# A change to a kernel

A Trainium2 kernel in raw Bass. Each change is traced through the code before it is run; then its result is given, and at the end why.

## The inputs

From the reference program:

~~~python
kernel_name = 'mk_dlrm_tower_d1_rec_r8_7ca2cd'
~~~

The reference program's inputs, by name, type and shape:

~~~text
dense_ctx: float32 [512, 16]
ids: int32 [512, 24]
tbl_0: float32 [1000, 16]
tbl_1: float32 [1000, 16]
tbl_2: float32 [1000, 16]
tbl_3: float32 [1000, 16]
tbl_4: float32 [125000, 16]
tbl_5: float32 [1250, 16]
tbl_6: float32 [1000, 16]
tbl_7: float32 [1000, 16]
tbl_8: float32 [1250, 16]
tbl_9: float32 [1250, 16]
tbl_10: float32 [1000, 16]
tbl_11: float32 [12500, 16]
tbl_12: float32 [12500, 16]
tbl_13: float32 [125000, 16]
tbl_14: float32 [1000, 16]
tbl_15: float32 [1000, 16]
tbl_16: float32 [12500, 16]
tbl_17: float32 [12500, 16]
tbl_18: float32 [1000, 16]
tbl_19: float32 [1000, 16]
tbl_20: float32 [125000, 16]
tbl_21: float32 [12500, 16]
tbl_22: float32 [1250, 16]
tbl_23: float32 [125000, 16]
W_top1: float32 [208, 512]
b_top1: float32 [512]
W_top2: float32 [512, 256]
b_top2: float32 [256]
W_top3: float32 [256, 1]
L0_rec_W0: float32 [576, 64]
L0_rec_W1: float32 [1536, 64]
L0_rec_W2: float32 [1536, 64]
~~~

## The kernel

This version passes the check below.

~~~python
from contextlib import ExitStack
import numpy as np
import concourse.bass as bass
from concourse import mybir
B, F, D = 512, 24, 16
H = 64
SIZES = [16] * 2 + [32] * 15
UNITS = len(SIZES)
STARTS = [sum(SIZES[:u]) for u in range(UNITS)]
LAST = UNITS - 1
ACT_STORES = {0: 2, 1: 3, 2: 4}
FIRST_STORES = 2
OWN_STORES = FIRST_STORES + len(ACT_STORES)
LATE = 2
UB = max(SIZES)
NS = UB // 2 * D
NU = 2 * NS
U, V, I, J = 8, 16, 3, 4
ROW = UB * I * D
COLS = B * F // 128
AXB, RXB, XCB = 4, 3, 6
GB = 8
FH = F // 2
GC = (FH + 1) * GB
M1, M2 = 512, 256
Q1, Q2 = M1 // 128, M2 // 128
BODY = STARTS[LAST]
def dlrm_tower(nc, table, ids, dense_t, w0a, w0b, w1, w2, wt1, bt1, wt2, bt2, wt3,
               sel, eye, mask, x0_rows, out):
    f32, i32 = mybir.dt.float32, mybir.dt.int32
    ALU, ACT, AX = mybir.AluOpType, mybir.ActivationFunctionType, mybir.AxisListType
    def products(u, jj, i):
        return 6 * u + 3 * jj + i + 1
    with ExitStack() as ctx:
        def sb(name, shape, dt=f32):
            return ctx.enter_context(nc.sbuf_tensor(name, shape, dt))
        def psum(name, shape):
            return ctx.enter_context(nc.psum_tensor(name, shape, f32))
        def sem(name):
            return ctx.enter_context(nc.semaphore(name))
        ids_sb = sb("ids_sb", [128, 2, COLS], i32)
        idx_sb = sb("idx_sb", [128, COLS], i32)
        w0a_sb = sb("w0a_sb", [128, I, H])
        w0b_sb = sb("w0b_sb", [128, I, H])
        w0_sb = sb("w0_sb", [128, I, H])
        w1_sb = sb("w1_sb", [128, I, J, H])
        w2_sb = sb("w2_sb", [128, FH, H])
        wt1a_sb = sb("wt1a_sb", [128, M1])
        wt1b_sb = sb("wt1b_sb", [H + D, M1])
        wt2_sb = sb("wt2_sb", [128, Q1, M2])
        wt3_sb = sb("wt3_sb", [128, Q2])
        bt1_sb = sb("bt1_sb", [128, Q1])
        bt2_sb = sb("bt2_sb", [128, Q2])
        sel_sb = sb("sel_sb", [128, J, 128])
        eye_sb = sb("eye_sb", [128, 128])
        mask_sb = sb("mask_sb", [128, GB])
        emb = sb("emb", [128, COLS, D])
        ax = sb("ax", [128, AXB, ROW])
        rx = sb("rx", [128, RXB, ROW])
        x0c = sb("x0c", [U * 4, XCB, GB, I, D])
        x0i = sb("x0i", [U * 4, I, GB, D])
        z1 = sb("z1", [128, 2, I, NU])
        x1_sb = sb("x1_sb", [128, 2, NS])
        z2 = sb("z2", [128, 2, 2, I, 2 * NU])
        x2_sb = sb("x2_sb", [128, NS])
        x2t = sb("x2t", [128, 2, 128])
        bd = sb("bd", [128, 2, 4, 2, FH + 1, GB])
        g_sb = sb("g_sb", [128, FH + 1, B])
        s1 = sb("s1", [128, B // 2])
        in_a = sb("in_a", [128, B])
        in_b = sb("in_b", [H + D, B])
        h1 = z2[:, 0, 0, 0:2].rearrange("p i n -> p (i n)").rearrange("p (q b) -> p q b", q=Q1)
        h2 = z2[:, 0, 0, 2].rearrange("p (q b) -> p q b", q=Q2)
        y_sb = sb("y_sb", [1, B])
        ring = psum("ring", [128, 4, 512])
        x1_ps = psum("x1_ps", [128, 512])
        x2_ps = psum("x2_ps", [128, 512])
        ps6 = psum("ps6", [128, 512])
        ps7 = psum("ps7", [128, 512])
        ids_in, mask_in, w0_in, consts_in, w1_in, w_in = (
            sem("ids_in"), sem("mask_in"), sem("w0_in"), sem("consts_in"), sem("w1_in"), sem("w_in"))
        idx_ready = sem("idx_ready")
        gathered = [sem("gathered_%d" % u) for u in range(UNITS)]
        stored = [sem("stored_%d" % u) for u in range(UNITS)]
        ax_in = [sem("ax_in_%d" % b) for b in range(AXB)]
        rx_in = [sem("rx_in_%d" % b) for b in range(RXB)]
        x0c_in = [sem("x0c_in_%d" % b) for b in range(XCB)]
        w0_ready = sem("w0_ready")
        z1_done, l1_done, x1_copied, s1_done = sem("z1_done"), sem("l1_done"), sem("x1_copied"), sem("s1_done")
        rep_done, z2_done, l2_done, x2_copied = sem("rep_done"), sem("z2_done"), sem("l2_done"), sem("x2_copied")
        x0_sorted, x0_turned, x2_turned, x2t_copied, bd_done = (
            sem("x0_sorted"), sem("x0_turned"), sem("x2_turned"), sem("x2t_copied"), sem("bd_done"))
        g_done, g_copied = sem("g_done"), sem("g_copied")
        in_ready_v = sem("in_ready_v")
        z3_done, z3_ready_v, z3_ready_a = sem("z3_done"), sem("z3_ready_v"), sem("z3_ready_a")
        h1_done, h1_ready_v, h1_ready_a = sem("h1_done"), sem("h1_ready_v"), sem("h1_ready_a")
        h2_done, h2_ready_v, h2_ready_a = sem("h2_done"), sem("h2_ready_v"), sem("h2_ready_a")
        y_done, y_ready, y_out = sem("y_done"), sem("y_ready"), sem("y_out")
        block = ctx.enter_context(nc.Block())
        def rows_of(u):
            m = SIZES[u] * I * D
            return x0_rows[u][0:V * m].rearrange("(v m) -> v m", m=m)
        def store(eng, u):
            n = SIZES[u]
            eng.wait_ge(gathered[u], 16 * I * n // 16)
            first = STARTS[u] * F // 128
            src = emb[:, first:first + I * n // 16].rearrange("p (h i) d -> p h (i d)", i=I)
            dst = rows_of(u).rearrange("(c h a) (b n) -> c (a b) h n", c=2, h=n // 16, b=n)
            eng.dma_start(dst[0], src).then_inc(stored[u], 16)
            eng.dma_start(dst[1][:, :, 0:2 * D], src[:, :, D:3 * D]).then_inc(stored[u], 16)
            eng.dma_start(dst[1][:, :, 2 * D:3 * D], src[:, :, 0:D]).then_inc(stored[u], 16)
        @block.sync
        def _(sp):
            def load(u):
                m = SIZES[u] * I * D
                rows = rows_of(u)
                sp.wait_ge(stored[u], 48)
                if u >= RXB:
                    sp.wait_ge(z1_done, u - RXB + 1)
                src = rows.rearrange("v (a n) -> v a n", a=1).to_broadcast([V, U, m])
                sp.dma_start(rx[:, u % RXB, 0:m], src).then_inc(rx_in[u % RXB], 16)
                if u >= AXB:
                    sp.wait_ge(z2_done, products(u - AXB, 1, I - 1))
                src = rows[0:U].rearrange("(a u) n -> a u n", a=1).to_broadcast([V, U, m])
                sp.dma_start(ax[:, u % AXB, 0:m], src).then_inc(ax_in[u % AXB], 16)
                if u >= XCB:
                    sp.wait_ge(x0_sorted, u - XCB + 1)
                q = SIZES[u] // GB
                sp.dma_start(x0c[0:q * U, u % XCB].rearrange("p b i d -> p (b i d)"),
                             rows[0:U].rearrange("u (q n) -> q u n", q=q)).then_inc(x0c_in[u % XCB], 16)
            sp.dma_start(ids_sb[:], ids).then_inc(ids_in, 16)
            sp.dma_start(w0a_sb[:], w0a).then_inc(w0_in, 16)
            sp.dma_start(w0b_sb[:], w0b).then_inc(w0_in, 16)
            sp.dma_start(mask_sb[:], mask).then_inc(mask_in, 16)
            sp.dma_start(sel_sb[:], sel).then_inc(consts_in, 16)
            sp.dma_start(eye_sb[:], eye).then_inc(consts_in, 16)
            sp.dma_start(w1_sb[:], w1).then_inc(w1_in, 16)
            for u in range(OWN_STORES):
                load(u)
            store(sp, OWN_STORES)
            for u in range(OWN_STORES, UNITS):
                if u + 1 < UNITS:
                    store(sp, u + 1)
                load(u)
            for dst, src in ((w2_sb, w2), (wt1a_sb, wt1[0:128]), (wt1b_sb, wt1[128:2 * H + H + D]),
                             (wt2_sb, wt2), (wt3_sb, wt3), (bt1_sb, bt1), (bt2_sb, bt2)):
                sp.dma_start(dst[:], src).then_inc(w_in, 16)
            sp.dma_start(in_b[H:H + D], dense_t).then_inc(w_in, 16)
            sp.wait_ge(y_ready, 2)
            sp.dma_start(out, y_sb[:]).then_inc(y_out, 16)
            sp.wait_ge(y_out, 16)
        @block.gpsimd
        def _(pool):
            pool.wait_ge(idx_ready, 1)
            for u in range(UNITS):
                first = STARTS[u] * F // 128
                for g in range(first, first + I * SIZES[u] // 16):
                    nc.gpsimd.indirect_dma_start(
                        out=emb[:, g, :], out_offset=None, in_=table[:, :],
                        in_offset=bass.IndirectOffsetOnAxis(ap=idx_sb[:, g:g + 1], axis=0),
                    ).then_inc(gathered[u], 16)
        @block.vector
        def _(dve):
            def layer1(u):
                n = SIZES[u]
                m = n * I * D
                dve.wait_ge(rx_in[u % RXB], 16 * (u // RXB + 1))
                dve.wait_ge(ax_in[u % AXB], 16 * (u // AXB + 1))
                if u >= 2:
                    dve.wait_ge(l1_done, u - 1)
                nc.vector.tensor_tensor(z1[:, u % 2, :, 0:n * D].rearrange("p i (b d) -> p i b d", d=D),
                                        ax[:, u % AXB, 0:m].rearrange("p (b i d) -> p i b d", i=I, d=D),
                                        rx[:, u % RXB, 0:m].rearrange("p (b i d) -> p i b d", i=I, d=D),
                                        ALU.mult).then_inc(z1_done, 1)
            def layer2(u, jj):
                n = SIZES[u]
                dve.wait_ge(rep_done, 2 * u + jj + 1)
                if jj == 0 and u >= 2:
                    dve.wait_ge(l2_done, u - 1)
                for i in range(I):
                    left = ax[:, u % AXB, 0:n * I * D].rearrange("p (b i d) -> p i b d", i=I, d=D)[:, i]
                    left = left.rearrange("p (a b) d -> p a b d", a=1).to_broadcast([128, 2, n, D])
                    nc.vector.tensor_tensor(
                        z2[:, u % 2, jj, i, 0:2 * n * D].rearrange("p (e s n) -> p e s n", e=2, s=2),
                        ring[:, 2 * jj:2 * jj + 2, 0:n * D].rearrange("p s (e n) -> p e s n", e=2),
                        left, ALU.mult).then_inc(z2_done, 1)
            def s1_by_sample(first, end):
                n = SIZES[first]
                at = slice(STARTS[first], STARTS[end - 1] + n)
                half = slice(at.start // 2, at.stop // 2)
                for s in range(2):
                    cp = nc.vector.tensor_copy(
                        in_a[0:H, at].rearrange("p (u s b) -> p u s b", s=2, b=n // 2)[:, :, s],
                        s1[s * H:(s + 1) * H, half].rearrange("p (u b) -> p u b", b=n // 2))
                return cp
            dve.wait_ge(ids_in, 16)
            nc.vector.tensor_tensor(idx_sb[:], ids_sb[:, 0], ids_sb[:, 1], ALU.add).then_inc(idx_ready, 1)
            dve.wait_ge(w0_in, 32)
            nc.vector.tensor_tensor(w0_sb[:], w0a_sb[:], w0b_sb[:], ALU.add).then_inc(w0_ready, 1)
            layer1(0)
            for u in range(UNITS):
                n = SIZES[u]
                layer2(u, 0)
                if LATE <= u < LAST:
                    layer1(u + 1)
                if u == LAST:
                    dve.wait_ge(s1_done, LAST)
                    s1_by_sample(0, SIZES.count(SIZES[0]))
                    s1_by_sample(SIZES.count(SIZES[0]), LAST)
                layer2(u, 1)
                if u < LATE:
                    layer1(u + 1)
                dve.wait_ge(x1_copied, u + 1)
                nc.vector.reduce_sum(s1[:, STARTS[u] // 2:(STARTS[u] + n) // 2],
                                     x1_sb[:, u % 2, 0:n // 2 * D].rearrange("p (b d) -> p b d", d=D), AX.X)\
                    .then_inc(s1_done, 1)
            for first, end, units in ((0, BODY, LAST), (BODY, B, UNITS)):
                dve.wait_ge(g_copied, units)
                nc.vector.tensor_copy(in_a[H:2 * H, first:end], g_sb[H:2 * H, FH, first:end]).then_inc(in_ready_v, 1)
                if first == 0:
                    dve.wait_ge(s1_done, UNITS)
                    s1_by_sample(LAST, UNITS)
            dve.wait_ge(z3_done, 1)
            nc.vector.tensor_copy(in_b[0:H, B // 2:B], x2_ps[H:2 * H, 0:B // 2]).then_inc(z3_ready_v, 1)
            for q in range(1, Q1, 2):
                dve.wait_ge(h1_done, q + 1)
                nc.vector.tensor_scalar(h1[:, q], ring[:, q], bt1_sb[:, q:q + 1], 0.0,
                                        ALU.add, ALU.max).then_inc(h1_ready_v, 1)
            dve.wait_ge(h2_done, 2)
            for c in range(2):
                at = slice(c * B // 2, (c + 1) * B // 2)
                nc.vector.tensor_scalar(h2[:, 1, at], x2_ps[:, at], bt2_sb[:, 1:2], 0.0, ALU.add, ALU.max)\
                    .then_inc(h2_ready_v, 1)
            for c, bank in enumerate((ps6, ps7)):
                dve.wait_ge(y_done, c + 1)
                nc.vector.tensor_copy(y_sb[:, c * B // 2:(c + 1) * B // 2], bank[c * H:c * H + 1, 0:B // 2])\
                    .then_inc(y_ready, 1)
        @block.tensor
        def _(pe):
            def main1(u):
                ns = SIZES[u] // 2 * D
                pe.wait_ge(z1_done, u + 1)
                if u >= 1:
                    pe.wait_ge(x1_copied, u)
                for i in range(I):
                    for s in range(2):
                        mm = nc.tensor.matmul(x1_ps[s * H:(s + 1) * H, 0:ns], w0_sb[:, i],
                                              z1[:, u % 2, i, s * ns:(s + 1) * ns], start=(i == 0), stop=(i == I - 1))
                mm.then_inc(l1_done, 1)
            def replicate(u, jj):
                ns = SIZES[u] // 2 * D
                pe.wait_ge(x1_copied, u + 1)
                if u >= 1:
                    pe.wait_ge(z2_done, products(u - 1, jj, I - 1))
                for e in range(2):
                    for s in range(2):
                        at = slice(s * H, (s + 1) * H)
                        mm = nc.tensor.matmul(ring[:, 2 * jj + s, e * ns:(e + 1) * ns], sel_sb[at, 2 * jj + e],
                                              x1_sb[at, u % 2, 0:ns], start=True, stop=True)
                mm.then_inc(rep_done, 1)
            def main2(u, jj):
                ns = SIZES[u] // 2 * D
                if jj == 0 and u >= 1:
                    pe.wait_ge(x2_copied, u)
                for i in range(I):
                    pe.wait_ge(z2_done, products(u, jj, i))
                    for e in range(2):
                        for s in range(2):
                            at = slice((2 * e + s) * ns, (2 * e + s + 1) * ns)
                            mm = nc.tensor.matmul(x2_ps[s * H:(s + 1) * H, 0:ns], w1_sb[:, i, 2 * jj + e],
                                                  z2[:, u % 2, jj, i, at], start=(jj == 0 and i == 0 and e == 0),
                                                  stop=(jj == 1 and i == I - 1 and e == 1))
                if jj == 1:
                    mm.then_inc(l2_done, 1)
            def x0_by_column(u):
                q = SIZES[u] // GB
                pe.wait_ge(x0_sorted, u + 1)
                if u >= 1:
                    pe.wait_ge(bd_done, u)
                for i in range(I):
                    mm = nc.tensor.matmul(ps6[:, 256 + i * 32:256 + i * 32 + q * U], x0i[0:q * U, i].rearrange("p b d -> p (b d)"),
                                          eye_sb[0:q * U, 0:q * U], start=True, stop=True)
                mm.then_inc(x0_turned, 1)
            def x2_by_column(u):
                pe.wait_ge(x2_copied, u + 1)
                for g in range(SIZES[u] // 16):
                    tp = nc.tensor.transpose(ps6[:, g * 128:(g + 1) * 128],
                                             x2_sb[:, g * 128:(g + 1) * 128], eye_sb[:])
                tp.then_inc(x2_turned, 1)
            def outer_sums(u):
                groups = SIZES[u] // 16
                pe.wait_ge(bd_done, u + 1)
                if u >= 1:
                    pe.wait_ge(g_copied, u)
                for s in range(2):
                    for g in range(groups):
                        q = s * groups + g
                        for c in range(2):
                            mm = nc.tensor.matmul(ps7[c * H:(c + 1) * H, q * GC:(q + 1) * GC],
                                                  x2t[:, g, s * H:(s + 1) * H],
                                                  bd[:, u % 2, q, c].rearrange("p k b -> p (k b)"),
                                                  start=True, stop=True)
                mm.then_inc(g_done, 1)
            def mlp_in_a(q, first, end):
                nc.tensor.matmul(ring[:, q, first:end], wt1a_sb[:, q * 128:(q + 1) * 128],
                                 in_a[:, first:end], start=(first == 0), stop=False)
            pe.wait_ge(consts_in, 32)
            pe.wait_ge(w0_ready, 1)
            main1(0)
            replicate(0, 0)
            replicate(0, 1)
            pe.wait_ge(w1_in, 16)
            for u in range(LAST):
                main2(u, 0)
                if u >= LATE:
                    main1(u + 1)
                if u >= 1:
                    outer_sums(u - 1)
                if u >= LATE:
                    replicate(u + 1, 0)
                main2(u, 1)
                if u >= LATE:
                    replicate(u + 1, 1)
                x0_by_column(u)
                x2_by_column(u)
                if u < LATE:
                    main1(u + 1)
                    replicate(u + 1, 0)
                    replicate(u + 1, 1)
            main2(LAST, 0)
            outer_sums(LAST - 1)
            main2(LAST, 1)
            x0_by_column(LAST)
            pe.wait_ge(w_in, 16 * 8)
            pe.wait_ge(in_ready_v, 1)
            mlp_in_a(0, 0, BODY)
            mlp_in_a(1, 0, BODY)
            x2_by_column(LAST)
            mlp_in_a(2, 0, BODY)
            outer_sums(LAST)
            mlp_in_a(3, 0, BODY)
            pe.wait_ge(g_copied, UNITS)
            for k in range(FH):
                for c, bank in enumerate((x1_ps, x2_ps)):
                    mm = nc.tensor.matmul(bank[c * H:(c + 1) * H, 0:B // 2], w2_sb[:, k],
                                          g_sb[:, k, c * B // 2:(c + 1) * B // 2],
                                          start=(k == 0), stop=(k == FH - 1))
            mm.then_inc(z3_done, 1)
            pe.wait_ge(in_ready_v, 2)
            for q in range(Q1):
                mlp_in_a(q, BODY, B)
            pe.wait_ge(z3_ready_a, 1)
            pe.wait_ge(z3_ready_v, 1)
            for q in range(Q1):
                nc.tensor.matmul(ring[:, q], wt1b_sb[:, q * 128:(q + 1) * 128], in_b[:], start=False, stop=True)\
                    .then_inc(h1_done, 1)
            for m, bank in enumerate((x1_ps, x2_ps)):
                for q in range(Q1):
                    if m == 0:
                        pe.wait_ge((h1_ready_a, h1_ready_v)[q % 2], q // 2 + 1)
                    mm = nc.tensor.matmul(bank[:], wt2_sb[:, q, m * 128:(m + 1) * 128], h1[:, q],
                                          start=(q == 0), stop=(q == Q1 - 1))
                mm.then_inc(h2_done, 1)
            pe.wait_ge(h2_ready_a, 1)
            for c, bank in enumerate((ps6, ps7)):
                nc.tensor.matmul(bank[c * H:c * H + 1, 0:B // 2], wt3_sb[:, 0:1], h2[:, 0, c * B // 2:(c + 1) * B // 2],
                                 start=True, stop=False)
            for c, bank in enumerate((ps6, ps7)):
                pe.wait_ge(h2_ready_v, c + 1)
                nc.tensor.matmul(bank[c * H:c * H + 1, 0:B // 2], wt3_sb[:, 1:2], h2[:, 1, c * B // 2:(c + 1) * B // 2],
                                 start=False, stop=True).then_inc(y_done, 1)
        @block.scalar
        def _(act):
            def copy(dst, src):
                return nc.scalar.activation(dst, src, ACT.Copy)
            def x1_copy(u):
                ns = SIZES[u] // 2 * D
                act.wait_ge(l1_done, u + 1)
                if u >= 2:
                    act.wait_ge(rep_done, 2 * (u - 1))
                    act.wait_ge(s1_done, u - 1)
                copy(x1_sb[:, u % 2, 0:ns], x1_ps[:, 0:ns]).then_inc(x1_copied, 1)
            def x2_copy(u):
                ns = SIZES[u] // 2 * D
                act.wait_ge(l2_done, u + 1)
                if u >= 1:
                    act.wait_ge(x2_turned, u)
                copy(x2_sb[:, 0:ns], x2_ps[:, 0:ns]).then_inc(x2_copied, 1)
            def x2t_copy(u):
                act.wait_ge(x2_turned, u + 1)
                if u >= 1:
                    act.wait_ge(g_done, u)
                m = SIZES[u] // 16 * 128
                copy(x2t[:].rearrange("p g c -> p (g c)")[:, 0:m], ps6[:, 0:m]).then_inc(x2t_copied, 1)
            def x0_sort(u):
                q = SIZES[u] // GB
                act.wait_ge(x0c_in[u % XCB], 16 * (u // XCB + 1))
                if u >= 1:
                    act.wait_ge(x0_turned, u)
                copy(x0i[0:q * U], x0c[0:q * U, u % XCB].rearrange("p b i d -> p i b d")).then_inc(x0_sorted, 1)
            def bd_build(u):
                q = SIZES[u] // GB
                act.wait_ge(x0_turned, u + 1)
                if u >= 2:
                    act.wait_ge(g_done, u - 1)
                src = ps6[:, 256:256 + I * 32].rearrange("p (i x) -> p i x", i=I)[:, :, 0:q * U]
                src = src.rearrange("p i (n w) -> p n i w", w=4)
                for b in range(GB):
                    dst = bd[:, u % 2, 0:q, :, 0:FH, b].rearrange("p q c (i w) -> p (q c) i w", w=4)
                    cp = nc.scalar.activation(dst, src, ACT.Copy, scale=mask_sb[:, b:b + 1])
                cp.then_inc(bd_done, 1)
            def g_copy(u):
                q = SIZES[u] // GB
                act.wait_ge(g_done, u + 1)
                copy(g_sb[:, :, STARTS[u]:STARTS[u] + SIZES[u]].rearrange("p k (q b) -> p q k b", b=GB),
                     ps7[:, 0:q * GC].rearrange("p (q k b) -> p q k b", q=q, b=GB)).then_inc(g_copied, 1)
            act.wait_ge(mask_in, 16)
            copy(bd[:, :, :, :, FH, :].rearrange("p a q c b -> p (a q c) b"),
                 mask_sb[:].rearrange("p (a b) -> p a b", a=1).to_broadcast([128, 16, GB]))
            for u in range(FIRST_STORES):
                store(act, u)
            x1_copy(0)
            for u in range(UNITS):
                if u in ACT_STORES:
                    store(act, ACT_STORES[u])
                if LATE <= u < LAST:
                    x1_copy(u + 1)
                if u >= 1:
                    g_copy(u - 1)
                x0_sort(u)
                x2_copy(u)
                x2t_copy(u)
                bd_build(u)
                if u < LATE:
                    x1_copy(u + 1)
            g_copy(LAST)
            act.wait_ge(z3_done, 1)
            copy(in_b[0:H, 0:B // 2], x1_ps[0:H, 0:B // 2]).then_inc(z3_ready_a, 1)
            act.wait_ge(w_in, 16 * 8)
            for q in range(0, Q1, 2):
                act.wait_ge(h1_done, q + 1)
                nc.scalar.activation(h1[:, q], ring[:, q], ACT.Relu, bias=bt1_sb[:, q:q + 1])\
                    .then_inc(h1_ready_a, 1)
            act.wait_ge(h2_done, 1)
            nc.scalar.activation(h2[:, 0], x1_ps[:], ACT.Relu, bias=bt2_sb[:, 0:1]).then_inc(h2_ready_a, 1)
def kernel(**inputs):
    import concourse.bacc as _bacc
    from concourse.bass_utils import run_bass_kernel_spmd as _run
    x = {k: np.asarray(v) for k, v in inputs.items()}
    tables = [x[f"tbl_{f}"] for f in range(F)]
    starts = np.cumsum([0] + [t.shape[0] for t in tables[:-1]]).astype(np.int32)
    ids_g = np.zeros((128, 2, COLS), np.int32)
    for u, n in enumerate(SIZES):
        for g in range(I * n // 16):
            col = STARTS[u] * F // 128 + g
            for a in range(128 // n):
                f = 8 * (g % I) + 128 // n * (g // I) + a
                ids_g[a * n:(a + 1) * n, 0, col] = x["ids"][STARTS[u]:STARTS[u] + n, f]
                ids_g[a * n:(a + 1) * n, 1, col] = starts[f]
    w0 = x["L0_rec_W0"].reshape(F, F, H)
    w0a = np.zeros((V, U, I, H), w0.dtype)
    w0b = np.zeros((V, U, I, H), w0.dtype)
    for v in range(V):
        for u in range(U):
            for i in range(I):
                f, h = 8 * i + u, 8 * ((i + v // 8) % I) + v % 8
                w0a[v, u, i] = w0[f, h]
                if v >= 8:
                    w0b[v, u, i] = w0[h, f]
    w1 = x["L0_rec_W1"].reshape(I, U, J, V, H).transpose(3, 1, 0, 2, 4).reshape(128, I, J, H)
    w2 = x["L0_rec_W2"].reshape(I, 2, 4, H, H).transpose(1, 3, 0, 2, 4).reshape(128, FH, H)
    sel = np.zeros((2, H, J, V, U), np.float32)
    for h in range(H):
        sel[:, h, h // V, h % V, :] = 1
    mask = np.zeros((128, GB), np.float32)
    for p in range(128):
        mask[p, p // D] = 1
    arrays = {
        "table": np.concatenate(tables, axis=0),
        "ids": ids_g,
        "dense_t": x["dense_ctx"].T,
        "w0a": w0a.reshape(128, I, H), "w0b": w0b.reshape(128, I, H), "w1": w1, "w2": w2,
        "wt1": x["W_top1"], "bt1": x["b_top1"].reshape(Q1, 128).T,
        "wt2": x["W_top2"].reshape(Q1, 128, M2).transpose(1, 0, 2), "bt2": x["b_top2"].reshape(Q2, 128).T,
        "wt3": x["W_top3"].reshape(Q2, 128).T,
        "sel": sel.reshape(128, J, 128), "eye": np.eye(128, dtype=np.float32), "mask": mask,
    }
    arrays = {k: np.ascontiguousarray(v) for k, v in arrays.items()}
    nc = _bacc.Bacc("TRN2", target_bir_lowering=False, num_devices=1)
    aps = {k: nc.dram_tensor(k, v.shape, mybir.dt.from_np(v.dtype), kind="ExternalInput").ap()
           for k, v in arrays.items()}
    out = nc.dram_tensor("y", (B, 1), mybir.dt.float32, kind="ExternalOutput").ap()
    x0_rows = nc.dram_tensor("x0_rows", (UNITS, V * ROW), mybir.dt.float32).ap()
    dlrm_tower(nc, x0_rows=x0_rows, out=out.rearrange("b o -> o b"), **aps)
    r = _run(nc, [arrays], core_ids=[0])
    return r.results[0]["y"]
~~~

## The check

Each version is built for the chip and then run in the instruction-level simulator with its race detector on. The run must end, and the outputs must be finite and agree with the reference within bounds. A version can fail by a data race, a semaphore race, a deadlock, NaN or inf, wrong values, a read of memory that it has not written, or a refusal by the build. The simulator fills memory that was never written with NaN and refuses most reads of bytes that still belong to an earlier tile.

## Change 1, to the kernel above

~~~diff
--- before.py
+++ after.py
@@ -8,10 +8,12 @@
 UNITS = len(SIZES)
 STARTS = [sum(SIZES[:u]) for u in range(UNITS)]
 LAST = UNITS - 1
-ACT_STORES = {0: 2, 1: 3, 2: 4}
+ACT_STORES = {0: 2, 1: 3, 2: 4, 3: 5}
 FIRST_STORES = 2
 OWN_STORES = FIRST_STORES + len(ACT_STORES)
 LATE = 2
+SWITCH = 5
+PIECES = [2] * 2 + [4] * 4 + [2] * 11
 UB = max(SIZES)
 NS = UB // 2 * D
 NU = 2 * NS
@@ -29,8 +31,10 @@
                sel, eye, mask, x0_rows, out):
     f32, i32 = mybir.dt.float32, mybir.dt.int32
     ALU, ACT, AX = mybir.AluOpType, mybir.ActivationFunctionType, mybir.AxisListType
-    def products(u, jj, i):
-        return 6 * u + 3 * jj + i + 1
+    def products(u, i):
+        return I * u + i + 1
+    def landed(u, buffers):
+        return 16 * sum(PIECES[w] for w in range(u % buffers, u + 1, buffers))
     with ExitStack() as ctx:
         def sb(name, shape, dt=f32):
             return ctx.enter_context(nc.sbuf_tensor(name, shape, dt))
@@ -51,17 +55,17 @@
         wt3_sb = sb("wt3_sb", [128, Q2])
         bt1_sb = sb("bt1_sb", [128, Q1])
         bt2_sb = sb("bt2_sb", [128, Q2])
-        sel_sb = sb("sel_sb", [128, J, 128])
+        sel_sb = sb("sel_sb", [128, 2, 128])
         eye_sb = sb("eye_sb", [128, 128])
         mask_sb = sb("mask_sb", [128, GB])
         emb = sb("emb", [128, COLS, D])
         ax = sb("ax", [128, AXB, ROW])
         rx = sb("rx", [128, RXB, ROW])
         x0c = sb("x0c", [U * 4, XCB, GB, I, D])
-        x0i = sb("x0i", [U * 4, I, GB, D])
+        x0i = sb("x0i", [I * 32, GB, D])
         z1 = sb("z1", [128, 2, I, NU])
         x1_sb = sb("x1_sb", [128, 2, NS])
-        z2 = sb("z2", [128, 2, 2, I, 2 * NU])
+        z2 = sb("z2", [128, 2, I, J * NU])
         x2_sb = sb("x2_sb", [128, NS])
         x2t = sb("x2t", [128, 2, 128])
         bd = sb("bd", [128, 2, 4, 2, FH + 1, GB])
@@ -69,8 +73,8 @@
         s1 = sb("s1", [128, B // 2])
         in_a = sb("in_a", [128, B])
         in_b = sb("in_b", [H + D, B])
-        h1 = z2[:, 0, 0, 0:2].rearrange("p i n -> p (i n)").rearrange("p (q b) -> p q b", q=Q1)
-        h2 = z2[:, 0, 0, 2].rearrange("p (q b) -> p q b", q=Q2)
+        h1 = z2[:, 0, 0].rearrange("p (q b) -> p q b", q=Q1)
+        h2 = z2[:, 0, 1, 0:Q2 * B].rearrange("p (q b) -> p q b", q=Q2)
         y_sb = sb("y_sb", [1, B])
         ring = psum("ring", [128, 4, 512])
         x1_ps = psum("x1_ps", [128, 512])
@@ -88,8 +92,8 @@
         w0_ready = sem("w0_ready")
         z1_done, l1_done, x1_copied, s1_done = sem("z1_done"), sem("l1_done"), sem("x1_copied"), sem("s1_done")
         rep_done, z2_done, l2_done, x2_copied = sem("rep_done"), sem("z2_done"), sem("l2_done"), sem("x2_copied")
-        x0_sorted, x0_turned, x2_turned, x2t_copied, bd_done = (
-            sem("x0_sorted"), sem("x0_turned"), sem("x2_turned"), sem("x2t_copied"), sem("bd_done"))
+        x0i_zeroed, x0_sorted, x0_turned, x2_turned, x2t_copied, bd_done = (
+            sem("x0i_zeroed"), sem("x0_sorted"), sem("x0_turned"), sem("x2_turned"), sem("x2t_copied"), sem("bd_done"))
         g_done, g_copied = sem("g_done"), sem("g_copied")
         in_ready_v = sem("in_ready_v")
         z3_done, z3_ready_v, z3_ready_a = sem("z3_done"), sem("z3_ready_v"), sem("z3_ready_a")
@@ -117,12 +121,16 @@
                 sp.wait_ge(stored[u], 48)
                 if u >= RXB:
                     sp.wait_ge(z1_done, u - RXB + 1)
-                src = rows.rearrange("v (a n) -> v a n", a=1).to_broadcast([V, U, m])
-                sp.dma_start(rx[:, u % RXB, 0:m], src).then_inc(rx_in[u % RXB], 16)
+                piece = m // PIECES[u]
+                parts = [slice(k * piece, (k + 1) * piece) for k in range(PIECES[u])]
+                for at in parts:
+                    src = rows[:, at].rearrange("v (a n) -> v a n", a=1).to_broadcast([V, U, piece])
+                    sp.dma_start(rx[:, u % RXB, at], src).then_inc(rx_in[u % RXB], 16)
                 if u >= AXB:
-                    sp.wait_ge(z2_done, products(u - AXB, 1, I - 1))
-                src = rows[0:U].rearrange("(a u) n -> a u n", a=1).to_broadcast([V, U, m])
-                sp.dma_start(ax[:, u % AXB, 0:m], src).then_inc(ax_in[u % AXB], 16)
+                    sp.wait_ge(z2_done, products(u - AXB, I - 1))
+                for at in parts:
+                    src = rows[0:U, at].rearrange("(a u) n -> a u n", a=1).to_broadcast([V, U, piece])
+                    sp.dma_start(ax[:, u % AXB, at], src).then_inc(ax_in[u % AXB], 16)
                 if u >= XCB:
                     sp.wait_ge(x0_sorted, u - XCB + 1)
                 q = SIZES[u] // GB
@@ -164,26 +172,26 @@
             def layer1(u):
                 n = SIZES[u]
                 m = n * I * D
-                dve.wait_ge(rx_in[u % RXB], 16 * (u // RXB + 1))
-                dve.wait_ge(ax_in[u % AXB], 16 * (u // AXB + 1))
+                dve.wait_ge(rx_in[u % RXB], landed(u, RXB))
+                dve.wait_ge(ax_in[u % AXB], landed(u, AXB))
                 if u >= 2:
                     dve.wait_ge(l1_done, u - 1)
                 nc.vector.tensor_tensor(z1[:, u % 2, :, 0:n * D].rearrange("p i (b d) -> p i b d", d=D),
                                         ax[:, u % AXB, 0:m].rearrange("p (b i d) -> p i b d", i=I, d=D),
                                         rx[:, u % RXB, 0:m].rearrange("p (b i d) -> p i b d", i=I, d=D),
                                         ALU.mult).then_inc(z1_done, 1)
-            def layer2(u, jj):
+            def layer2(u, i):
                 n = SIZES[u]
-                dve.wait_ge(rep_done, 2 * u + jj + 1)
-                if jj == 0 and u >= 2:
-                    dve.wait_ge(l2_done, u - 1)
-                for i in range(I):
-                    left = ax[:, u % AXB, 0:n * I * D].rearrange("p (b i d) -> p i b d", i=I, d=D)[:, i]
-                    left = left.rearrange("p (a b) d -> p a b d", a=1).to_broadcast([128, 2, n, D])
-                    nc.vector.tensor_tensor(
-                        z2[:, u % 2, jj, i, 0:2 * n * D].rearrange("p (e s n) -> p e s n", e=2, s=2),
-                        ring[:, 2 * jj:2 * jj + 2, 0:n * D].rearrange("p s (e n) -> p e s n", e=2),
-                        left, ALU.mult).then_inc(z2_done, 1)
+                if i == 0:
+                    dve.wait_ge(rep_done, u + 1)
+                    if u >= 2:
+                        dve.wait_ge(l2_done, u - 1)
+                left = ax[:, u % AXB, 0:n * I * D].rearrange("p (b i d) -> p i b d", i=I, d=D)[:, i]
+                left = left.rearrange("p (a b) d -> p a b d", a=1).to_broadcast([128, J, n, D])
+                right = ring[:].rearrange("p (s h) (j n) -> p (h j) s n", s=2, j=2)
+                nc.vector.tensor_tensor(
+                    z2[:, u % 2, i, 0:J * n * D].rearrange("p (j s n) -> p j s n", j=J, s=2),
+                    right[:, :, :, 0:n // 2 * D], left, ALU.mult).then_inc(z2_done, 1)
             def s1_by_sample(first, end):
                 n = SIZES[first]
                 at = slice(STARTS[first], STARTS[end - 1] + n)
@@ -201,15 +209,18 @@
             for u in range(UNITS):
                 n = SIZES[u]
                 layer2(u, 0)
-                if LATE <= u < LAST:
+                layer2(u, 1)
+                if LATE <= u <= SWITCH:
                     layer1(u + 1)
                 if u == LAST:
                     dve.wait_ge(s1_done, LAST)
                     s1_by_sample(0, SIZES.count(SIZES[0]))
                     s1_by_sample(SIZES.count(SIZES[0]), LAST)
-                layer2(u, 1)
+                layer2(u, 2)
                 if u < LATE:
                     layer1(u + 1)
+                if SWITCH <= u < LAST - 1:
+                    layer1(u + 2)
                 dve.wait_ge(x1_copied, u + 1)
                 nc.vector.reduce_sum(s1[:, STARTS[u] // 2:(STARTS[u] + n) // 2],
                                      x1_sb[:, u % 2, 0:n // 2 * D].rearrange("p (b d) -> p b d", d=D), AX.X)\
@@ -247,42 +258,40 @@
                         mm = nc.tensor.matmul(x1_ps[s * H:(s + 1) * H, 0:ns], w0_sb[:, i],
                                               z1[:, u % 2, i, s * ns:(s + 1) * ns], start=(i == 0), stop=(i == I - 1))
                 mm.then_inc(l1_done, 1)
-            def replicate(u, jj):
+            def replicate(u):
                 ns = SIZES[u] // 2 * D
                 pe.wait_ge(x1_copied, u + 1)
                 if u >= 1:
-                    pe.wait_ge(z2_done, products(u - 1, jj, I - 1))
-                for e in range(2):
+                    pe.wait_ge(z2_done, products(u - 1, I - 1))
+                for jj in range(2):
+                    for t in range(4):
+                        at = slice(t * 32, (t + 1) * 32)
+                        mm = nc.tensor.matmul(ring[:, t, jj * NS:jj * NS + ns], sel_sb[at, jj], x1_sb[at, u % 2, 0:ns],
+                                              start=True, stop=True)
+                mm.then_inc(rep_done, 1)
+            def main2(u, i):
+                ns = SIZES[u] // 2 * D
+                if i == 0 and u >= 1:
+                    pe.wait_ge(x2_copied, u)
+                pe.wait_ge(z2_done, products(u, i))
+                for j in range(J):
                     for s in range(2):
-                        at = slice(s * H, (s + 1) * H)
-                        mm = nc.tensor.matmul(ring[:, 2 * jj + s, e * ns:(e + 1) * ns], sel_sb[at, 2 * jj + e],
-                                              x1_sb[at, u % 2, 0:ns], start=True, stop=True)
-                mm.then_inc(rep_done, 1)
-            def main2(u, jj):
-                ns = SIZES[u] // 2 * D
-                if jj == 0 and u >= 1:
-                    pe.wait_ge(x2_copied, u)
-                for i in range(I):
-                    pe.wait_ge(z2_done, products(u, jj, i))
-                    for e in range(2):
-                        for s in range(2):
-                            at = slice((2 * e + s) * ns, (2 * e + s + 1) * ns)
-                            mm = nc.tensor.matmul(x2_ps[s * H:(s + 1) * H, 0:ns], w1_sb[:, i, 2 * jj + e],
-                                                  z2[:, u % 2, jj, i, at], start=(jj == 0 and i == 0 and e == 0),
-                                                  stop=(jj == 1 and i == I - 1 and e == 1))
-                if jj == 1:
+                        at = slice((2 * j + s) * ns, (2 * j + s + 1) * ns)
+                        mm = nc.tensor.matmul(x2_ps[s * H:(s + 1) * H, 0:ns], w1_sb[:, i, j], z2[:, u % 2, i, at],
+                                              start=(i == 0 and j == 0), stop=(i == I - 1 and j == J - 1))
+                if i == I - 1:
                     mm.then_inc(l2_done, 1)
             def x0_by_column(u):
-                q = SIZES[u] // GB
                 pe.wait_ge(x0_sorted, u + 1)
                 if u >= 1:
                     pe.wait_ge(bd_done, u)
-                for i in range(I):
-                    mm = nc.tensor.matmul(ps6[:, 256 + i * 32:256 + i * 32 + q * U], x0i[0:q * U, i].rearrange("p b d -> p (b d)"),
-                                          eye_sb[0:q * U, 0:q * U], start=True, stop=True)
+                mm = nc.tensor.matmul(ps6[:, 256:256 + I * 32], x0i[:].rearrange("p b d -> p (b d)"),
+                                      eye_sb[0:I * 32, 0:I * 32], start=True, stop=True)
                 mm.then_inc(x0_turned, 1)
-            def x2_by_column(u):
+            def x2_by_column(u, built):
                 pe.wait_ge(x2_copied, u + 1)
+                if built:
+                    pe.wait_ge(bd_done, built)
                 for g in range(SIZES[u] // 16):
                     tp = nc.tensor.transpose(ps6[:, g * 128:(g + 1) * 128],
                                              x2_sb[:, g * 128:(g + 1) * 128], eye_sb[:])
@@ -307,35 +316,34 @@
             pe.wait_ge(consts_in, 32)
             pe.wait_ge(w0_ready, 1)
             main1(0)
-            replicate(0, 0)
-            replicate(0, 1)
+            replicate(0)
             pe.wait_ge(w1_in, 16)
-            for u in range(LAST):
+            for u in range(UNITS):
+                if u > LATE:
+                    main2(u - 1, 2)
+                if SWITCH < u < LAST:
+                    main1(u + 1)
+                if u > LATE:
+                    x2_by_column(u - 1, u)
                 main2(u, 0)
-                if u >= LATE:
+                if u >= 1:
+                    outer_sums(u - 1)
+                main2(u, 1)
+                if LATE <= u <= SWITCH:
                     main1(u + 1)
-                if u >= 1:
-                    outer_sums(u - 1)
-                if u >= LATE:
-                    replicate(u + 1, 0)
-                main2(u, 1)
-                if u >= LATE:
-                    replicate(u + 1, 1)
                 x0_by_column(u)
-                x2_by_column(u)
                 if u < LATE:
+                    main2(u, 2)
+                    x2_by_column(u, u)
                     main1(u + 1)
-                    replicate(u + 1, 0)
-                    replicate(u + 1, 1)
-            main2(LAST, 0)
-            outer_sums(LAST - 1)
-            main2(LAST, 1)
-            x0_by_column(LAST)
+                if u < LAST:
+                    replicate(u + 1)
+            main2(LAST, 2)
             pe.wait_ge(w_in, 16 * 8)
             pe.wait_ge(in_ready_v, 1)
             mlp_in_a(0, 0, BODY)
             mlp_in_a(1, 0, BODY)
-            x2_by_column(LAST)
+            x2_by_column(LAST, UNITS)
             mlp_in_a(2, 0, BODY)
             outer_sums(LAST)
             mlp_in_a(3, 0, BODY)
@@ -377,7 +385,7 @@
                 ns = SIZES[u] // 2 * D
                 act.wait_ge(l1_done, u + 1)
                 if u >= 2:
-                    act.wait_ge(rep_done, 2 * (u - 1))
+                    act.wait_ge(rep_done, u - 1)
                     act.wait_ge(s1_done, u - 1)
                 copy(x1_sb[:, u % 2, 0:ns], x1_ps[:, 0:ns]).then_inc(x1_copied, 1)
             def x2_copy(u):
@@ -395,9 +403,13 @@
             def x0_sort(u):
                 q = SIZES[u] // GB
                 act.wait_ge(x0c_in[u % XCB], 16 * (u // XCB + 1))
+                if u == 0:
+                    act.wait_ge(x0i_zeroed, 1)
                 if u >= 1:
                     act.wait_ge(x0_turned, u)
-                copy(x0i[0:q * U], x0c[0:q * U, u % XCB].rearrange("p b i d -> p i b d")).then_inc(x0_sorted, 1)
+                for i in range(I):
+                    cp = copy(x0i[i * 32:i * 32 + q * U], x0c[0:q * U, u % XCB, :, i])
+                cp.then_inc(x0_sorted, 1)
             def bd_build(u):
                 q = SIZES[u] // GB
                 act.wait_ge(x0_turned, u + 1)
@@ -417,22 +429,33 @@
             act.wait_ge(mask_in, 16)
             copy(bd[:, :, :, :, FH, :].rearrange("p a q c b -> p (a q c) b"),
                  mask_sb[:].rearrange("p (a b) -> p a b", a=1).to_broadcast([128, 16, GB]))
+            act.wait_ge(consts_in, 32)
+            nc.scalar.activation(x0i[:].rearrange("p b d -> p (b d)"), eye_sb[0:I * 32], ACT.Copy,
+                                 scale=0.0).then_inc(x0i_zeroed, 1)
             for u in range(FIRST_STORES):
                 store(act, u)
             x1_copy(0)
             for u in range(UNITS):
                 if u in ACT_STORES:
                     store(act, ACT_STORES[u])
-                if LATE <= u < LAST:
+                if u > LATE:
+                    x2_copy(u - 1)
+                if SWITCH < u < LAST:
                     x1_copy(u + 1)
+                if u > LATE:
+                    x2t_copy(u - 1)
+                x0_sort(u)
                 if u >= 1:
                     g_copy(u - 1)
-                x0_sort(u)
-                x2_copy(u)
-                x2t_copy(u)
+                if LATE <= u <= SWITCH:
+                    x1_copy(u + 1)
+                if u < LATE:
+                    x2_copy(u)
+                    x2t_copy(u)
+                    x1_copy(u + 1)
                 bd_build(u)
-                if u < LATE:
-                    x1_copy(u + 1)
+            x2_copy(LAST)
+            x2t_copy(LAST)
             g_copy(LAST)
             act.wait_ge(z3_done, 1)
             copy(in_b[0:H, 0:B // 2], x1_ps[0:H, 0:B // 2]).then_inc(z3_ready_a, 1)
@@ -469,9 +492,10 @@
                     w0b[v, u, i] = w0[h, f]
     w1 = x["L0_rec_W1"].reshape(I, U, J, V, H).transpose(3, 1, 0, 2, 4).reshape(128, I, J, H)
     w2 = x["L0_rec_W2"].reshape(I, 2, 4, H, H).transpose(1, 3, 0, 2, 4).reshape(128, FH, H)
-    sel = np.zeros((2, H, J, V, U), np.float32)
-    for h in range(H):
-        sel[:, h, h // V, h % V, :] = 1
+    sel = np.zeros((4, 2, V, 2, V, U), np.float32)
+    for v in range(V):
+        for j in range(2):
+            sel[:, j, v, j, v, :] = 1
     mask = np.zeros((128, GB), np.float32)
     for p in range(128):
         mask[p, p // D] = 1
@@ -483,7 +507,7 @@
         "wt1": x["W_top1"], "bt1": x["b_top1"].reshape(Q1, 128).T,
         "wt2": x["W_top2"].reshape(Q1, 128, M2).transpose(1, 0, 2), "bt2": x["b_top2"].reshape(Q2, 128).T,
         "wt3": x["W_top3"].reshape(Q2, 128).T,
-        "sel": sel.reshape(128, J, 128), "eye": np.eye(128, dtype=np.float32), "mask": mask,
+        "sel": sel.reshape(128, 2, 128), "eye": np.eye(128, dtype=np.float32), "mask": mask,
     }
     arrays = {k: np.ascontiguousarray(v) for k, v in arrays.items()}
     nc = _bacc.Bacc("TRN2", target_bir_lowering=False, num_devices=1)
~~~

### Trace

1. The hunks, in order.
- Constants: `ACT_STORES` gains 3: 5, so `OWN_STORES` is 6. `SWITCH`=5 and `PIECES` are new.
- Helpers: `products(u, i)` counts 3 per unit. `landed` sums pieces.
- Buffers: `sel_sb` [128,2,128], `x0i` [96,8,16], `z2` [128,2,3,2048]. `h1`/`h2` are re-aliased on `z2`. New semaphore `x0i_zeroed`.
- SP loads: `rx` and `ax` arrive in pieces.
- DVE: `layer2(u, i)` does all four j at once. `layer1` runs up to two units ahead after `SWITCH`.
- PE: `replicate(u)` uses four 32-row tiles on `ring`. `main2(u, i)`, one-matmul `x0_by_column`, `x2_by_column(u, built)`, and a new main loop.
- ACT: `x1_copy` waits `rep_done` u-1. `x0_sort` is split over i, `x0i` is zeroed, and the main loop is reordered.
- Host: `sel` is repacked.

2. Does the store/load order still close? SP loads 0..5 and then stores 6. Store 5 is issued at the head of ACT iteration 3. Iteration 2 of ACT needs loads up to 3 (`x1_copy(3)` needs `layer1(3)`), and store 3 was issued in iteration 1. load(5) needs `z1_done` 3 and `z2_done` products(1,2)=6, both from units 1 and 2. No cycle.

3. Do piece counts confuse the semaphores? For u=4, `rx` slot 1 holds units 1 and 4, so `landed(4,3)` = 16*(2+4) = 96, the full total. load(4) issues only after `z1_done` 2, that is after `layer1(1)` has met its own total. Only full totals are awaited, as the Trainium skill's DMA page asks, so closed. For `ax`, u=4 waits products(0,2)=3, all reads of unit 0. Piece sizes divide: 768/2, 1536/4, 1536/2.

4. Is `replicate` right and legal? Row tile t covers partitions 32t..32t+31, that is s=t//2, h=t%2. `sel` maps local row 16j+v to column block jj=j, so the feature block is 2h+jj. It writes `ring[:, t, jj*256:jj*256+ns]`, at most 256 columns. Each row tile has its own bank, which the PSUM page requires of concurrent row tiles. Start partitions 0/32/64/96 are the ones the TensorE page lists. The view "p (s h) (j n) -> p (h j) s n" gives strides 256 (count 4), 1024 (count 2), 1. The h stride of 512 is twice the j stride, so the merge holds. `z2` is laid out (j s n), and `main2` reads slice (2j+s)*ns. This matches. VectorE has one PSUM input (`ring`) and one SBUF input (`left`), which is legal.

5. `x0i`: who writes all 96 rows? For units 0 and 1, q*U=16, so rows 16..31, 48..63 and 80..95 are left out by `x0_sort`. `copy(...eye_sb[0:I * 32]..., scale=0.0)` writes all rows after `consts_in` 32, and `x0_sort(0)` waits `x0i_zeroed` 1. The matmul gives `ps6[:, 256:352]`, column i*32+x, as `bd_build` reads it. ACT output starts are 0/32/64. Closed.

6. Aliases: `h1` is 4*512=2048, all of `z2[:,0,0]`. `h2` takes 1024 of `z2[:,0,1]`. Both are written after `h1_done`/`h2_done`, behind the last `main2` on PE. Closed.

7. Does the new order deadlock? Iteration 2: PE `main1(3)` wants `z1_done` 4, and DVE issues `layer1(3)` after `layer2(2,1)`, with `l1_done` 2 met. `replicate(3)` wants `x1_copied` 4 and `z2_done` 9. ACT reaches `x1_copy(3)` after `x0_sort(2)` and `g_copy(1)`, and the latter's `g_done` 2 comes from `outer_sums(1)`, earlier on PE. At u=5 DVE does `layer1(6)`, then `layer1(7)` with `l1_done` 6. PE does `main1(6)` in iteration 5 and `main1(7)` in iteration 6. At the end `layer1(16)` is issued at u=14 and `main1(16)` at u=15. No cycle seen.

8. Bank of `ps6`: does PE write while ACT reads? `x0_by_column(u)` wants `x0_sorted` u+1, and `x0_sort(u)` follows `x2t_copy(u-1)` on ACT, whose queue the PSUM page calls strict FIFO. `x2_by_column(u-1, u)` wants `bd_done` u, so `bd_build(u-1)` has read columns 256 and up. `x2t_copy(u-2)` stands before `bd_build(u-1)`. Closed.

9. `x2t`: who orders its write against its read? Writer: `x2t_copy(u)` ends in `.then_inc(x2t_copied, 1)`. Reader: `outer_sums(u)`, which the diff leaves alone, reads `x2t[:, g, s * H:(s + 1) * H]` after only `pe.wait_ge(bd_done, u + 1)` and `pe.wait_ge(g_copied, u)`. No line anywhere waits on `x2t_copied`. In the old ACT loop `x2t_copy(u)` stood before `bd_build(u)`, so `bd_done` u+1 covered it.

New ACT order: for units 0 and 1 `x2t_copy(u)` still precedes `bd_build(u)`. Iteration 2 has neither `u > LATE` nor `u < LATE`, so it does `x0_sort(2)`, `g_copy(1)`, `x1_copy(3)`, `bd_build(2)`. `bd_done` becomes 3. Only iteration 3 does `x2_copy(2)` and then `x2t_copy(2)`.

PE iteration 3: `main2(2,2)`, `x2_by_column(2, 3)`, `main2(3,0)`, `outer_sums(2)`. The last wants `bd_done` 3, already met, since `x2_by_column(2, 3)` waited for it, and `g_copied` 2, which `g_copy(1)` gave in iteration 2.

10. Does another wait order it? `x2t_copy(2)` cannot start before `x2_turned` 3, which the transposes just ahead on PE give. Between them and `outer_sums(2)` stands only `main2(3,0)`. It waits `x2_copied` 3, which precedes `x2t_copy(2)` on ACT, and `z2_done` products(3,0)=10. `layer2(3,0)` on DVE waits `rep_done` 4 and `l2_done` 2. `replicate(3)` was issued in PE iteration 2, so nothing there depends on `x2t_copy(2)`. The read of `x2t` by PE and the write by ACT are unordered. The reverse direction is guarded by `act.wait_ge(g_done, u)`, which only covers the previous unit's reads.

11. Does it recur? For units 3..15 the pattern is the same. For LAST, `x2t_copy(LAST)` comes after `bd_build(LAST)`, and `outer_sums(LAST)` waits `bd_done` 17 with only `mlp_in_a(2, 0, BODY)` in between. The same gap.

12. Other places: `x2_sb` is guarded by `x2_turned`, `x2_ps` by `x2_copied`, `x1_sb` by `rep_done` and `s1_done`, and `bd` slots by `g_done` u-1. These close.

13. Weighing: the one fault is the lost order between `x2t_copy(u)` and `outer_sums(u)`, first at unit 2. It is missing on every schedule, because no chain of waits joins the two. Stale `x2t` could also give wrong values, but the race detector should meet the unordered pair first. The forecast is a data race on `x2t`.

Verdict before the run: it fails with a data race (chance of passing: 4 in 100).

### Result

The version failed with a data race.

~~~text
RaceCondition: Single-core race (core 0)
WRITE(x2t) without proper synchronization with prior op READ(x2t) which is PE instruction #153, but this WRITE is only synchronized with PE instructions through #143.
Prior Instruction I-974 :  PE Matmult out=[dt.float32@ps7_set+32768:[[512, 64], [1, 104]]] in=[dt.float32@bd_set+104:[[1664, 128], [1, 104]], dt.float32@x2t_set:[[256, 128], [1, 64]]] start_tensor_calc=True stop_tensor_calc=True tile_size=(128, 64) tile_position=(0, 64) 
Current Instruction I-2000 : ACT Activation wait:S[g_done]>=2 out=[dt.float32@x2t_set:[[256, 128], [1, 256]]] in=[dt.float32@ps6_set:[[512, 128], [1, 256]], 0, 1, 0] func=ActivationFunctionType.Copy  update:S[x2t_copied]++1
~~~

## Trying a fix

Step 9 found it. `S[g_done]>=2` with 256 columns marks the write as `x2t_copy(2)`; PE instruction #153, `bd_set+104` at `tile_position=(0, 64)`, is the c=1 read in `outer_sums(2)`. That read needs its own wait on `x2t_copied`; one line there serves every unit, LAST included.

~~~diff
--- before.py
+++ after.py
@@ -300,4 +300,5 @@
                 groups = SIZES[u] // 16
                 pe.wait_ge(bd_done, u + 1)
+                pe.wait_ge(x2t_copied, u + 1)
                 if u >= 1:
                     pe.wait_ge(g_copied, u)
~~~

Each `x2t_copy(u)` adds one to `x2t_copied`, so u + 1 puts `outer_sums(u)` behind its own copy; `g_done` still guards the next overwrite. The new risk is a deadlock: the copy needs `x2_turned` u + 1 and `g_done` u, both from earlier PE work, and the `x1_copy` ahead of it on ACT needs a `main1` that PE also issues first. No cycle shows. Units after 2 were not reached, so a later hidden fault remains possible. Chance of passing: 90 in 100.

The patched version passed the check.

The pass confirms that the wait cures the fault; the patched version was not run on a chip. It adds no needless order and keeps the whole change: `outer_sums(u)` gives up only running ahead of its own `x2t_copy(u)`. "Units after 2 were not reached" is false: `main2(3, 0)` stands before `outer_sums(2)` on PE, so unit 3 had begun.

## Why change 1 failed

The deciding rule is from the code: between two engines, at least one count that the reader awaits must follow the write that feeds it. Before the change, ACT's order put that write ahead of `bd_build(u)`. The Trainium skill's architecture overview says engines run in parallel and synchronize only through semaphores. A chip could therefore use unit 1's `x2t` in group 0; group 1 had never been written. Chip run: not run.

The trace in hindsight. The forecast of a data race on `x2t` was right. Step 9 decided it, and step 10 then ruled out any other ordering chain. The result settles the doubt whether a hidden chain orders the pair. Step 11's recurrence at later units is not in the message, but the wait in the patched version covers every unit, and the pass shows no second fault in the check. The trace did not note that group 1 of `x2t` is unwritten before unit 2, since units 0 and 1 copy 128 columns each.

To carry over. When a copy is moved past another instruction whose semaphore its reader awaits, check whether that semaphore was the only one through which the reader waited for the copy; a semaphore that is incremented but never awaited, as `x2t_copied` was, is one place to look.
